# A change to a kernel

A Trainium2 kernel in raw Bass. Each change is traced through the code before it is run; then its result is given, and at the end why.

## The inputs

From the reference program:

~~~python
kernel_name = 'mk_flamingo_gated_d2_seqx_r4_f7f0a2'
~~~

The reference program's inputs, by name, type and shape:

~~~text
x: float32 [8, 256, 256]
ctx_1024: float32 [8, 120, 256]
mask_Bx1x1xS2_ff0: float32 [8, 1, 1, 120]
g_xattn: float32 [2]
g_ffn: float32 [2]
L0_xattn_Wq: float32 [256, 256]
L0_xattn_bq: float32 [256]
L0_xattn_Wk: float32 [256, 256]
L0_xattn_bk: float32 [256]
L0_xattn_Wv: float32 [256, 256]
L0_xattn_bv: float32 [256]
L0_xattn_Wo: float32 [256, 256]
L0_xattn_bo: float32 [256]
L0_ffn_router_w: float32 [256, 8]
L0_ffn_w_gate: float32 [8, 256, 688]
L0_ffn_w_up: float32 [8, 256, 688]
L0_ffn_w_down: float32 [8, 688, 256]
L1_xattn_Wq: float32 [256, 256]
L1_xattn_bq: float32 [256]
L1_xattn_Wk: float32 [256, 256]
L1_xattn_bk: float32 [256]
L1_xattn_Wv: float32 [256, 256]
L1_xattn_bv: float32 [256]
L1_xattn_Wo: float32 [256, 256]
L1_xattn_bo: float32 [256]
L1_ffn_router_w: float32 [8, 256]
L1_ffn_w1_all: float32 [8, 256, 256]
L1_ffn_w2_all: float32 [8, 256, 256]
~~~

## The kernel

This version passes the check below. Parts that the changes do not touch are left out, as marked.

~~~python
from contextlib import ExitStack
import concourse.bass as bass
from concourse import mybir
F32 = mybir.dt.float32
BF16 = mybir.dt.bfloat16
I32 = mybir.dt.int32
U32 = mybir.dt.uint32
ALU = mybir.AluOpType
ACT = mybir.ActivationFunctionType
X = mybir.AxisListType.X
P = 128
NEG = -1000000000.0
def need(eng, sem, value):
    if not isinstance(value, int) or value > 0:
        eng.wait_ge(sem, value)
def apart(eng, passed, *waits):
    for sem, v in waits:
        need(eng, sem, v)
    if any(not isinstance(v, int) for _, v in waits):
        eng.sem_inc(passed, 1)
def flamingo_kernel(nc, x, ctx_rows, mask, g_xattn, g_ffn, attn_w, attn_b, router_w, experts, out):
    NB, S, D = x.shape
    K = ctx_rows.shape[1]
# ... lines 24 to 26 left out
    KT = D // P
    NT = NB * S // P
    QT = S // P
    NU = NT
    Q4 = 32
    NE = router_w[0].shape[1]
    TOPK = 2
    HID = [experts[0][0].shape[2], experts[1][0].shape[2]]
    KD = [-(-h // P) for h in HID]
    ROWS = NT * P * TOPK
    EARLY = 5
    N1 = -(-(EARLY * NT * P // NB * TOPK - NE * (P - 1)) // P)
    HALF = P // 2
    most = {x: min(NE, (ROWS // P - x) * P // (HALF + 1)) for x in range(ROWS // P - NE + 1, ROWS // P + 1)}
    FULL = min(f for f in range(ROWS // P) if all(2 * max(x - f, 0) + n <= NE for x, n in most.items()))
    BLOCKS = FULL + NE
    NSEG = NE + 1
    F2 = FULL - N1
    LIST2 = 36
    REGION = NT * P + P
    DX = D + 2
    UPW = [2 * HID[0], HID[1]]
    EW = [KT * UPW[l] + KD[l] * D for l in range(2)]
# ... lines 50 to 58 left out
    with es:
        def sb(name, shape, dt=F32):
            return es.enter_context(nc.sbuf_tensor(name, shape, dt))
        def sem(name):
            return es.enter_context(nc.semaphore(name))
        x_sb = sb("x_sb", [P, NT, D])
        w_all = sb("w_all", [P, NE * EW[0]])
        w_att = sb("w_att", [P, 4, KT, D])
# ... lines 67 to 83 left out
        q_flat = sb("q_flat", [P, 2 * KT * 2 * S])
# ... lines 85 to 93 left out
        share = sb("share", [P, 3968])
# ... lines 95 to 104 left out
        hT = share[:, 1376:2144].rearrange("p (c n) -> p c n", c=6)
        xgT = share[:, 2144:2400].rearrange("p (k n) -> p k n", k=KT)
# ... lines 107 to 168 left out
        woff_i = sb("woff_i", [P, BLOCKS], I32)
# ... lines 170 to 187 left out
        jrow = sb("jrow", [P, N1])
        jrow_x = sb("jrow_x", [P, N1])
# ... lines 190 to 192 left out
        ps = es.enter_context(nc.psum_tensor("ps", [P, 8, 512], F32))
        L_x = [sem(f"x_loaded{i}") for i in range(4)]
        L_wk, L_wq, L_wv, L_wo = (sem(f"attn_w{n}_loaded") for n in "kqvo")
# ... lines 196 to 228 left out
        p_o = sem("o_psum")
        p_x2, p_lg, p_rk = (sem(n) for n in ("xn2T_psum", "logits_psum", "rank_psum"))
# ... lines 231 to 236 left out
        d_ct, d_rec, d_cn, d_c = (sem(n) for n in ("ctx_by_query", "reciprocal_ready", "ctx_divided", "cT_ready"))
# ... lines 238 to 245 left out
        d_l2 = sem("rest_blocks_step")
        d_cnt = sem("counts_ready")
        d_pad = sem("pad_rows_ready")
        d_top = sem("top_logits_shifted")
        d_m = sem("mask_split_step")
        d_tm = sem("top_max_ready")
        d_comb, d_c1 = (sem(n) for n in ("combined", "combine_step"))
# ... lines 253 to 258 stand in the diff
        g_z = sem("zeros_ready")
        d_bo = sem("bias_rows_step")
        g_id = sem("token_numbers_ready")
        d_e0 = sem("first_experts_ready")
        d_xid = sem("block_tokens_read")
        g_dest = sem("block_rows_ready")
# ... lines 265 to 283 left out
        def run_blocks(l, step):
            for j in range(BLOCKS):
                step(j, j % U3, j == 0, j == BLOCKS - 1)
        J0 = (0, BLOCKS)
        def loads(l, j):
            n = [sum(1 if i < FULL else 2 for i in range(j % NSEM, z, NSEM)) for z in (BLOCKS, j + 1)]
            return n[0] * l + n[1]
        def stored(l, j):
            return D_y[j % NSEM], 16 * (BLOCKS // NSEM * l + j // NSEM + 1)
        def block_x(l, j):
            return (xg, xg_ring)[l][:, j % UX[l], :]
        def block_y(l, j):
            return (y_sb, y_ring)[l][:, j % UX[l], :]
# ... lines 297 to 306 stand in the diff
            ups, down = experts[l][:-1], experts[l][-1]
            dst = slot[:, 0:KT * UPW[l]].rearrange("p (k n) -> p k n", k=KT)
            for i, w in enumerate(ups):
                pace(i)
                eng.dma_start(dst[:, :, i * HID[l]:(i + 1) * HID[l]],
                              w[bass.ds(e, 1), :, :].rearrange("e (k p) n -> p (e k) n", p=P)).then_inc(loaded, 16)
# ... lines 313 to 322 stand in the diff
        PAD_AT = (4, 6)
        def write_pad(eng, e):
            row = eng.value_load(pad_i[0:1, e:e + 1], min_val=0, max_val=NE * REGION - P)
            eng.dma_start(xs_dram[bass.ds(row, P), :], zrow).then_inc(D_pad, 16)
        @block.sync
        def _(sp):
            xv = x.rearrange("b (t p) d -> p (b t) d", p=P)
            def load_att(l, i, s):
                sp.dma_start(w_att[:, i, :, :], attn_w[l][i].rearrange("(k p) n -> p k n", p=P)).then_inc(s, 16)
            def load_wo(l):
                for m in range(2):
                    sp.dma_start(w_att[64 * m:64 * m + 64, 3, :, :],
                                 attn_w[l][3][P * m:P * m + P, :].rearrange("(h r) n -> r h n", h=2)).then_inc(L_wo, 16)
            def load_ctx(h):
                sp.dma_start(ctx_sb[0:K, 4 * h:4 * h + 4, :],
                             ctx_rows[4 * h:4 * h + 4, :, :].rearrange("b k d -> k b d")).then_inc(L_ctx[h], 16)
            load_ctx(0)
            sp.dma_start(x_sb[:, 0:2, :], xv[:, 0:2, :]).then_inc(L_x[0], 16)
            load_att(0, 1, L_wk)
            load_att(0, 0, L_wq)
            load_att(0, 2, L_wv)
# ... lines 344 to 346 left out
            load_ctx(1)
            load_wo(0)
# ... lines 349 to 356 left out
            for l in range(2):
                for e in range(NE - 1 if l == 0 else NE):
# ... lines 359 to 361 left out
                    def pace(i):
                        if i % 2 == 0:
                            sp.wait_ge(p_o, NU * l + min(2 * e + 1 + i // 2, NU - 3))
# ... lines 365 to 367 left out
                def load_block(j):
                    J, U = J0[l] + j, UX[l]
# ... lines 370 to 374 left out
                    row = sp.value_load(xrow_i[0:1, j:j + 1], min_val=0, max_val=NE * REGION)
                    n = P if j < FULL else HALF
                    sp.dma_start(block_x(l, j)[0:n, :], xs_dram[bass.ds(row, n), :]).then_inc(L_xg[j % NSEM], 16)
                    if j >= FULL:
                        row = sp.value_load(srow_i[0:1, j - FULL:j - FULL + 1], min_val=0, max_val=NE * REGION)
                        sp.dma_start(block_x(l, j)[HALF:P, :], xs_dram[bass.ds(row, HALF), :]).then_inc(L_xg[j % NSEM], 16)
# ... lines 381 to 384 left out
                if l == 0:
# ... lines 386 to 391 left out
                    for j in range(2, N1 - 5):
# ... lines 393 to 395 left out
                    for e in range(SP_PADS[0]):
                        load_block(N1 - 5 + e)
                        write_pad(sp, e)
                    load_block(N1 - 1)
                else:
                    for j in range(N1):
                        load_block(j)
                    sp.wait_ge(d_pad, 2)
                    sp.wait_ge(g_z, 4)
                    for e in range(SP_PADS[1]):
# ... lines 406 to 415 stand in the diff
                for b in range(EARLY, NB):
                    for t in range(2):
                        sp.wait_ge(*scattered(NB * l + b, t))
                sp.wait_ge(d_l2, LIST2 * l + 17)
# ... lines 420 to 429 stand in the diff
                for b in range(NB):
                    sp.dma_start(yg[:, b, :, :, :].rearrange("p t k d -> p t (k d)"),
                                 ys_dram[b * QT * P * TOPK:(b + 1) * QT * P * TOPK, :].rearrange(
                                     "(t p k) d -> p t (k d)", t=QT, k=TOPK)).then_inc(D_gl[b], 16)
            ov = out.rearrange("b (t p) d -> p b t d", p=P)
            for b in range(NB):
# ... lines 436 to 440 left out
        def _(g):
# ... lines 442 to 467 left out
            def late_consts():
# ... lines 469 to 478 left out
                ramp(thr_half[:], NT, HALF, HALF, 0).then_inc(C_g, 1)
                ramp(jrow[:], N1, 1, 0, 0).then_inc(C_g, 1)
                ramp(jrow_x[:], N1, P, -REGION, 0).then_inc(C_g, 1)
                ramp(tokid[:], NT, TOPK * P, 0, TOPK).then_inc(C_g, 1)
                ramp(spare[:], BLOCKS, P, ROWS, 1).then_inc(C_g, 1)
# ... lines 484 to 488 left out
            def part_consts():
                g.tensor_copy(ident_b[:], ident[:]).then_inc(C_sel, 1)
                g.tensor_copy(sel_sum[:], sel[:]).then_inc(C_sum, 1)
                for n in range(4):
                    for part in range(1, 3):
                        g.wait_ge(C_sum, 2 * n + part)
                        g.affine_select(out=sel_sum[:], in_=sel_sum[:], compare_op=ALU.not_equal, fill=-1.0,
                                        base=-Q4 * n - 4 * part, pattern=[[-1, 4]], channel_multiplier=1).then_inc(C_sum, 1)
                g.wait_ge(C_sum, 9)
                g.tensor_copy(sel_rows[:, :, :], sel_sum[:, :].unsqueeze(2).to_broadcast([P, 4, K])).then_inc(C_sel, 1)
            def rstd(mv, ve, out_, nm, ready, s_ve, s_pw, v_, s_out):
                g.tensor_scalar(nm, mv[0], -1.0, None, ALU.mult).then_inc(s_ve, 1)
# ... lines 501 to 504 left out
                g.tensor_tensor(nm, nm, out_, ALU.mult).then_inc(s_out, 1)
# ... lines 506 to 545 left out
            for l in range(2):
# ... lines 547 to 554 left out
                for u in range(NU):
                    b, even, nxt = at(u)
                    B, G = NB * l + b, NU * l + u
                    if even:
# ... lines 559 to 566 left out
                        if u == NU - 2:
                            g.wait_ge(p_o, G)
# ... lines 569 to 583 left out
                def up_done(j, n):
                    g.wait_ge(b_up, 4 * j + n if l == 0 else 4 * BLOCKS + j + 1)
# ... lines 586 to 624 left out
        def _(a):
# ... lines 626 to 636 left out
            for l in range(2):
# ... lines 638 to 654 left out
                def xnT_evac(B, bank):
                    a.wait_ge(p_xnT, B + 1)
                    need(a, p_q, 2 * B)
                    a.copy(xn1T[:, :, :], ps[:, bank, :].rearrange("p (k n) -> p k n", k=KT)).then_inc(a_xnT, 1)
# ... lines 659 to 667 left out
                def max_evac(G):
                    a.wait_ge(p_m, G + 1)
                    need(a, p_e, G)
                    a.copy(mT, ps[:, 0, 0:P]).then_inc(a_m, 1)
                def exp(G, h):
                    a.wait_ge(p_e, G + 1)
                    need(a, p_pv[h], G)
                    src = ps[0:K, 4 + 2 * h:6 + 2 * h, :]
                    dst = probs[0:K, h, :, :, :].rearrange("p g j q -> p g (j q)")
                    b = G % NU // 2
                    if l == 0:
                        a.activation(dst, src, ACT.Exp, bias=mask_col[0:K, b:b + 1]).then_inc(a_e[h], 1)
                    else:
                        a.activation(dst, src, ACT.Exp).then_inc(a_e[h], 1)
# ... lines 682 to 689 left out
                def x2_evac(G):
                    a.wait_ge(p_x2, G + 1)
                    need(a, p_lg, G)
                    a.copy((xn2T_last if G % NU >= NU - 2 else xn2T)[:, :, :],
# ... lines 694 to 751 left out
                    if l == 1 and not even and b + 4 < NB:
                        weigh(b + 4, 0)
                G1 = G0 + NU - 1
                def last_pad(n):
                    a.wait_ge(d_pad, l + 1)
                    a.wait_ge(g_z, 2 * l + 2)
                    write_pad(a, SP_PADS[l] + n)
# ... lines 759 to 774 stand in the diff
                        last_pad(j - PAD_AT[0])
# ... lines 776 to 782 stand in the diff
                def y_evac(j):
                    a.wait_ge(b_y, BLOCKS + j + 1)
                    if j >= RING:
                        a.wait_ge(*stored(1, j - RING))
                    a.copy(block_y(1, j), ps[:, 6, 0:D]).then_inc(e_y, 1)
                def blk1(j, u, first, last):
                    a.wait_ge(b_up, 4 * BLOCKS + j + 1)
                    a.wait_ge(e_h, 2 * BLOCKS + j - 1)
                    a.activation(act_pair[:, j % 2, :], ps[:, j % 2, 0:HID[1]], ACT.Relu).then_inc(e_act, 1)
                    if j >= 1:
                        hT_evac(j - 1)
                    if j >= 2:
                        y_evac(j - 2)
# ... lines 796 to 805 left out
                    if last:
                        hT_evac(j)
                        y_evac(j - 1)
                        y_evac(j)
                run_blocks(l, (blk0, blk1)[l])
        @block.vector
        def _(v):
            v.memset(mask_f, 0.0).then_inc(C_mf, 1)
            v.memset(cumb[:], 0.0)
            def first_consts():
# ... lines 816 to 820 left out
                v.tensor_scalar(qs[:, :], emask[:, :], 0.25, None, ALU.mult).then_inc(C_qs, 1)
                v.wait_ge(C_qs, 1)
            def query_bias(l):
                v.wait_ge(*((L_qk, 32) if l == 0 else (L_small1, 48)))
                v.tensor_tensor(bq4[:, l, :, :], bq[:, l, :].unsqueeze(2).to_broadcast([P, KT, 2]),
                                qs[:, :].unsqueeze(1).to_broadcast([P, KT, 2]), ALU.mult).then_inc(C_q, 1)
            def split_mask(piece):
                a, z = ((0, 2), (2, 4), (4, NB))[piece]
                part_f, part_hi, at_ = mask_f[:, a:z, :], mask_hi[:, a:z, :], 6 * piece
# ... lines 830 to 832 left out
                v.tensor_scalar(part_f, part_f, mk[:, 0:1], -NEG, ALU.mult, ALU.mult).then_inc(d_m, 1)
                v.wait_ge(d_m, at_ + 1)
                for part in range(1, 3):
                    v.tensor_copy(part_hi, part_f).then_inc(d_m, 1)
                    v.wait_ge(d_m, at_ + 2 * part)
                    v.scalar_tensor_tensor(out=part_f, in0=part_hi, scalar=mk[:, 1:2] if part == 1 else sel[:, 2:3], in1=part_f,
                                           op0=ALU.mult, op1=ALU.add).then_inc(d_m, 1)
                    v.wait_ge(d_m, at_ + 2 * part + 1)
                v.tensor_copy(mask3[:, a:z, :], part_f).then_inc(d_m, 1)
            def split_bias(l):
                v.tensor_scalar(bo[:, :], bo[:, :], mk[:, 0:1], -0.25, ALU.mult, ALU.mult).then_inc(d_bo, 1)
                v.wait_ge(d_bo, 5 * l + 1)
                for part in range(1, 3):
                    v.tensor_copy(bo_rows[:, :], bo[:, :]).then_inc(d_bo, 1)
                    v.wait_ge(d_bo, 5 * l + 2 * part)
                    v.scalar_tensor_tensor(out=bo[:, :], in0=bo_rows[:, :], scalar=mk[:, 1:2] if part == 1 else sel[:, 2:3],
                                           in1=bo[:, :], op0=ALU.mult, op1=ALU.add).then_inc(d_bo, 1)
                    v.wait_ge(d_bo, 5 * l + 2 * part + 1)
                v.tensor_copy(bo_rows[:, :], bo[:, :]).then_inc(C_bo, 1)
            for l in range(2):
# ... lines 853 to 862 left out
                def combine(L, b):
                    v.wait_ge(D_gl[b], 16 * (L + 1))
                    for k in range(TOPK):
                        for t in range(2):
# ... lines 867 to 869 left out
                            v.scalar_tensor_tensor(out=xt, in0=yg[:, b, t, k, :], scalar=wcomb[:, 2 * b + t, k:k + 1],
                                                   in1=xt, op0=ALU.mult, op1=ALU.add).then_inc(d_comb if k else d_c1, 1)
# ... lines 872 to 890 left out
                def divide(G):
                    for h in range(2):
                        v.wait_ge(p_pv[h], G + 1)
                    v.transpose(ctx_q[:, 0:4 * P], ps[:, 4, :]).then_inc(d_ct, 1)
                    v.wait_ge(d_ct, G + 1)
# ... lines 896 to 898 left out
                    v.tensor_tensor(ctx_n.rearrange("p (n e d) -> p e n d", n=8, e=2),
                                    ctx_q[:, :].rearrange("p (e r) -> p e r", e=2)[:, :, 0:8 * Q4].rearrange(
                                        "p e (n c) -> p e n c", n=8)[:, :, :, 0:DH],
                                    recT[:, :, :].unsqueeze(3).to_broadcast([P, 2, 8, DH]), ALU.mult).then_inc(d_cn, 1)
# ... lines 903 to 905 left out
                def residual(G):
                    qt = G % 2
                    v.wait_ge(p_o, G + 1)
                    xt = x_sb[:, G % NU, :]
                    v.scalar_tensor_tensor(out=xt, in0=out_psum(G), scalar=tg[:, l:l + 1], in1=xt,
                                           op0=ALU.mult, op1=ALU.add).then_inc(d_o, 1)
# ... lines 912 to 916 left out
                def logits_copy(G, bank):
                    v.wait_ge(p_lg, G + 1)
# ... lines 919 to 949 left out
                def slots(B):
                    v.wait_ge(d_rk, B + 1)
                    v.tensor_tensor(prod[:, :, :, :], onehot[:, :, :, :],
                                    rk[:, :, :].unsqueeze(2).to_broadcast([P, 2, TOPK, NE]), ALU.mult).then_inc(d_r2, 1)
# ... lines 954 to 966 left out
                def list_full(part):
                    F = 14 * l
                    if part == 0:
# ... lines 970 to 976 left out
                        v.tensor_tensor(full_c, lower[:, 0:NE, 0:NE], full_n.unsqueeze(1).to_broadcast([P, NE, NE]), ALU.mult).then_inc(d_l1, 1)
# ... lines 978 to 980 left out
                        v.tensor_tensor(full_j, jrow[:, :].unsqueeze(2).to_broadcast([P, N1, NE]),
                                        full_at.unsqueeze(1).to_broadcast([P, N1, NE]), ALU.is_ge).then_inc(d_l1, 1)
                        v.tensor_scalar(full_u, full_at, -1.0, float(N1), ALU.mult, ALU.add).then_inc(d_l1, 1)
                        v.wait_ge(d_l1, F + 5)
                        v.tensor_reduce(be[:, 0:N1], full_j, X, ALU.add).then_inc(d_l1, 1)
                        v.wait_ge(d_l1, F + 6)
                        v.scalar_tensor_tensor(out=used[:, :], in0=full_u, scalar=0.0, in1=full_n, op0=ALU.max, op1=ALU.min).then_inc(d_l1, 1)
                    if part == 1:
                        v.wait_ge(d_l1, F + 7)
                        v.tensor_tensor(full_j, full_j, full_at.unsqueeze(1).to_broadcast([P, N1, NE]), ALU.mult).then_inc(d_l1, 1)
                        v.wait_ge(d_l1, F + 8)
                        v.scalar_tensor_tensor(out=seg_row[:, 0:NE], in0=used[:, :], scalar=float(P), in1=eR[:, :],
                                               op0=ALU.mult, op1=ALU.add).then_inc(d_l1, 1)
# ... lines 994 to 996 left out
                        v.scalar_tensor_tensor(out=full_t, in0=full_x, scalar=-float(P), in1=jrow_x[:, :],
                                               op0=ALU.mult, op1=ALU.add).then_inc(d_l1, 1)
                        v.wait_ge(d_l1, F + 12)
                        v.scalar_tensor_tensor(out=xrow_i[:, 0:N1], in0=be[:, 0:N1], scalar=float(REGION), in1=full_t,
                                               op0=ALU.mult, op1=ALU.add).then_inc(d_l1, 1)
                        v.tensor_scalar(woff_i[:, 0:N1], be[:, 0:N1], float(EW[l]), None, ALU.mult).then_inc(d_l1, 1)
                def x_evac(j):
                    J, rows = J0[l] + j, block_x(l, j)
                    w = J % RING
                    v.wait_ge(b_x, J + 1)
                    if j == 0:
                        v.wait_ge(d_l1, 14 * (l + 1))
                    need(v, g_dest, J - RING + 1)
                    v.scalar_tensor_tensor(out=xid[:, w:w + 1], in0=rows[:, D + 1:D + 2], scalar=be[:, j:j + 1],
                                           in1=rows[:, D:D + 1], op0=ALU.not_equal, op1=ALU.add).then_inc(d_xid, 1)
                    need(v, b_up, 4 * j if l == 0 else 4 * BLOCKS + j)
                    v.tensor_copy(xgT[:, :, :], ps[:, 2 if j == 0 else 7, 0:KT * P].rearrange("p (k n) -> p k n", k=KT)).then_inc(e_x, 1)
# ... lines 1014 to 1038 left out
                if l == 0:
                    v.wait_ge(L_mcol, 16)
                    v.tensor_scalar(mask_col[0:K, :], mask_col[0:K, :], NEG, None, ALU.mult).then_inc(C_v, 2)
# ... lines 1042 to 1087 left out
                def list_rest(part):
# ... lines 1089 to 1102 left out
                    if part == 1:
                        v.wait_ge(d_l2, F + 3)
                        v.tensor_tensor(rest_c, lower[:, :, :], rest_len.unsqueeze(1).to_broadcast([P, NE, NE]),
                                        ALU.mult).then_inc(d_l2, 1)
# ... lines 1107 to 1110 left out
                    if part == 2:
                        v.wait_ge(d_l2, F + 6)
                        v.tensor_scalar(rest_u, rest_at[:, 0:NE], -1.0, float(F2), ALU.mult, ALU.add).then_inc(d_l2, 1)
# ... lines 1114 to 1116 left out
                        v.scalar_tensor_tensor(out=seg_off[:, 1:NSEG + 1], in0=rest_at, scalar=-float(P), in1=seg_row[:, :],
                                               op0=ALU.mult, op1=ALU.add).then_inc(d_l2, 1)
# ... lines 1119 to 1126 left out
                    if part == 4:
                        v.wait_ge(d_l2, F + 12)
                        v.tensor_reduce(be[:, N1:FULL], cmp, X, ALU.add).then_inc(d_l2, 1)
                        v.wait_ge(d_l2, F + 13)
                        v.tensor_tensor(cmp, cmp, rest_d.unsqueeze(1).to_broadcast([P, F2, NSEG]), ALU.mult).then_inc(d_l2, 1)
                        v.wait_ge(d_l2, F + 14)
                        v.tensor_reduce(rest_x, cmp, X, ALU.add).then_inc(d_l2, 1)
                    if part == 5:
                        v.wait_ge(d_l2, F + 15)
                        v.scalar_tensor_tensor(out=xrow_i[:, N1:FULL], in0=rest_j, scalar=float(P), in1=rest_x,
                                               op0=ALU.mult, op1=ALU.add).then_inc(d_l2, 1)
                        v.wait_ge(d_l2, F + 16)
                        v.tensor_scalar(woff_i[:, N1:FULL], be[:, N1:FULL], float(NE), float(EW[l]),
                                        ALU.min, ALU.mult).then_inc(d_l2, 1)
                        v.wait_ge(d_l2, F + 17)
                        v.scalar_tensor_tensor(out=seg_half[:, 0:NE], in0=used2, scalar=float(P), in1=seg_row[:, 0:NE],
                                               op0=ALU.mult, op1=ALU.add).then_inc(d_l2, 1)
# ... lines 1144 to 1151 left out
                    if part == 7:
# ... lines 1153 to 1155 left out
                        v.tensor_tensor(rest_c, lower[:, :, :], rest_len.unsqueeze(1).to_broadcast([P, NE, NE]),
                                        ALU.mult).then_inc(d_l2, 1)
                        v.wait_ge(d_l2, F + 23)
                        v.tensor_reduce(rest_at[:, 0:NE], rest_c, X, ALU.add).then_inc(d_l2, 1)
                    if part == 8:
# ... lines 1161 to 1163 left out
                        v.scalar_tensor_tensor(out=srow_i[:, :], in0=rest_len, scalar=float(HALF), in1=seg_half[:, 0:NE],
                                               op0=ALU.mult, op1=ALU.add).then_inc(d_l2, 1)
                        v.wait_ge(d_l2, F + 26)
                        v.scalar_tensor_tensor(out=seg_off[:, 1:NSEG + 1], in0=rest_at, scalar=-float(HALF), in1=seg_half[:, :],
                                               op0=ALU.mult, op1=ALU.add).then_inc(d_l2, 1)
# ... lines 1169 to 1176 left out
                    if part == 10:
                        v.wait_ge(d_l2, F + 30)
                        v.tensor_reduce(be[:, FULL:BLOCKS], cmp_h, X, ALU.add).then_inc(d_l2, 1)
                        v.wait_ge(d_l2, F + 31)
                        v.tensor_scalar(woff_i[:, FULL:BLOCKS], be[:, FULL:BLOCKS], float(NE), float(EW[l]),
                                        ALU.min, ALU.mult).then_inc(d_l2, 1)
                        v.wait_ge(d_l2, F + 32)
                        v.tensor_tensor(cmp_h, cmp_h, rest_d.unsqueeze(1).to_broadcast([P, NE, NSEG]), ALU.mult).then_inc(d_l2, 1)
                    if part == 11:
# ... lines 1186 to 1188 left out
                        v.scalar_tensor_tensor(out=xrow_i[:, FULL:BLOCKS], in0=j_h, scalar=float(HALF), in1=x_h,
                                               op0=ALU.mult, op1=ALU.add).then_inc(d_l2, 1)
                        v.wait_ge(d_l2, F + 35)
                        v.tensor_scalar(be[HALF:P, FULL:BLOCKS], iota8[HALF:P, :], 1.0, None, ALU.add).then_inc(d_l2, 1)
# ... lines 1193 to 1198 left out
                def top_weights():
# ... lines 1200 to 1203 left out
                    v.scalar_tensor_tensor(out=zsum[:, :], in0=zsum[:, :], scalar=1e-6 if l == 0 else 0.0, in1=wcomb[:, :, 0],
                                           op0=ALU.mult, op1=ALU.add).then_inc(C_v, 1)
# ... lines 1206 to 1208 left out
                    v.tensor_scalar(zsum[:, :], zsum[:, :], tg[:, 2 + l:3 + l], None, ALU.mult).then_inc(C_v, 1)
                    v.wait_ge(C_v, 2 + 6 * l + 5)
                    v.tensor_tensor(wcomb[:, :, :], top8[:, :, 0:TOPK], zsum[:, :].unsqueeze(2).to_broadcast([P, NT, TOPK]),
                                    ALU.mult).then_inc(C_v, 1)
                    v.wait_ge(C_v, 2 + 6 * l + 6)
                def y_evac(j):
                    v.wait_ge(b_y, j + 1)
                    if j >= U3:
                        v.wait_ge(*stored(0, j - U3))
                    if j == 0:
                        v.wait_ge(d_c, NU)
                    v.tensor_copy(block_y(0, j), ps[:, 6, 0:D]).then_inc(e_y, 1)
# ... lines 1221 to 1226 left out
                def beside0(j):
                    if j == 0:
                        route2(B1 - 1)
                        logits_copy(G1 - 1, LAST_LOGITS[l][1])
                    if j == 1:
                        logits_copy(G1, LAST_LOGITS[l][2])
                        route1(B1)
                        top_shift()
                    if j == 2:
                        route2(B1)
                        counts_done()
                    if 3 <= j <= 8:
                        list_rest(2 * (j - 3))
                        list_rest(2 * (j - 3) + 1)
                def beside1(j):
# ... lines 1242 to 1254 left out
                        counts_done()
                    if 6 <= j <= 8:
                        list_rest(2 * (j - 6))
                        list_rest(2 * (j - 6) + 1)
                    if j == 9:
                        top_shift()
                    if 10 <= j <= 15:
# ... lines 1262 to 1291 stand in the diff
                def blk1(j, u, first, last):
                    if not last:
                        if j + 1 == N1:
                            v.wait_ge(d_l2, LIST2 + 17)
                        if j + 1 == FULL:
# ... lines 1297 to 1303 stand in the diff
                if l == 0:
                    top_weights()
            for b in range(NB):
                combine(1, b)
        @block.tensor
        def _(t):
            t.wait_ge(C_id, 2)
            for l in range(2):
# ... lines 1312 to 1318 left out
                def k_proj(h, m):
                    t.wait_ge(a_ctx, 4 * l + 2 * h + 2)
                    for k in range(KT):
                        i = t.matmul(ps[:, BANK_K[l][h][m], 0:4 * K], w_att[:, 1, k, m * P:(m + 1) * P],
# ... lines 1323 to 1325 left out
                def v_proj(B, bank):
                    b = B % NB
                    t.wait_ge(a_ctx, 4 * l + 2 * (b // 4) + 2)
                    for k in range(KT):
                        i = t.matmul(ps[0:K, bank, 0:D], ctxT[:, k, b, :], w_att[:, 2, k, :], start=(k == 0), stop=(k == KT - 1))
                    i.then_inc(p_v, 1)
                def x_t(B, bank):
                    t.wait_ge(a_xn1, B + 1)
                    for k in range(KT):
                        for q in range(QT):
                            i = t.transpose(ps[:, bank, k * S + q * P:k * S + (q + 1) * P], xn1[:, q, k * P:(k + 1) * P], ident[:, :])
                    i.then_inc(p_xnT, 1)
                def q_proj(B, m, bank):
                    t.wait_ge(a_xnT, B + 1)
                    for k in range(KT):
                        i = t.matmul(ps[:, bank, 0:S], w_att[:, 0, k, m * P:(m + 1) * P], xn1T[:, k, :],
# ... lines 1342 to 1390 left out
                def out_proj(G):
# ... lines 1392 to 1394 left out
                    t.matmul(out_psum(G), ones[:, :], bo_rows[:, :], start=False, stop=True).then_inc(p_o, 1)
# ... lines 1396 to 1401 left out
                def route(G, bank):
# ... lines 1403 to 1406 left out
                    i.then_inc(p_lg, 1)
# ... lines 1408 to 1431 left out
                if l == 0:
# ... lines 1433 to 1439 left out
                    t.wait_ge(L_wk, 16)
# ... lines 1441 to 1443 left out
                    t.wait_ge(L_wq, 16)
                    for m in range(KT):
                        q_proj(B0, m, (3, 1)[m])
                    t.wait_ge(L_wv, 16)
# ... lines 1448 to 1456 left out
                else:
                    t.wait_ge(e_x, BLOCKS)
                    t.wait_ge(e_y, BLOCKS)
                    ctx_t(0)
                    ctx_t(1)
                    t.wait_ge(L_wk, 32)
# ... lines 1463 to 1467 left out
                    t.wait_ge(L_wv, 32)
# ... lines 1469 to 1473 left out
                    t.wait_ge(L_wq, 32)
# ... lines 1475 to 1491 left out
                for u in range(NU):
# ... lines 1493 to 1510 left out
                    if u >= 1:
                        t.wait_ge(d_ct, G)
# ... lines 1513 to 1551 left out
                    if u == NU - 1:
# ... lines 1553 to 1555 left out
                        first_off = t.value_load(woff_i[0:1, 0:1], min_val=EW[l], max_val=NE * EW[l])
# ... lines 1557 to 1572 left out
                def up(j, off):
                    t.wait_ge(e_x, J0[l] + j + 1)
                    for n, (bank, col, w) in enumerate(UP[l]):
                        if l == 0:
                            need(t, e_h, 2 * j - 1 + n // 2) if n % 2 else need(t, e_act, 2 * j - 1 + n // 2)
                        else:
                            t.wait_ge(e_act, 2 * BLOCKS + j - 1)
                            bank = j % 2
                        if l == 0 and n == 3 and j in (1, 3):
                            t.wait_ge(d_rk, B1 + j // 2)
                        if l == 0 and n == 3 and j == 2:
                            t.wait_ge(d_lg, G1 + 1)
                        for k in range(KT):
                            r = P if j < FULL else HALF
                            i = t.matmul(ps[0:r, bank, 0:w], xgT[:, k, 0:r], w_all[:, bass.ds(off + (k * UPW[l] + col - EW[l]), w)],
                                         start=(k == 0), stop=(k == KT - 1))
                            if j >= FULL:
                                at_ = (j - FULL) * EW[l] + k * UPW[l] + col
# ... lines 1591 to 1605 stand in the diff
                                t.wait_ge(a_x2, G1 + 1)
                        n = min(P, HID[0] - at_)
                        i = t.transpose(ps[0:n, 4 + c // 4, (c % 4) * P:(c % 4 + 1) * P], h_sb[:, at_:at_ + n], ident[:, :])
# ... lines 1609 to 1624 stand in the diff
                    for c, _, r in DOWN[l]:
                        n = P if j < FULL else HALF
                        h = hT[0:r, c + KD[1] * (j % 2) * l, :]
                        i = t.matmul(ps[0:n, 6, 0:D], h[:, 0:n],
                                     w_all[0:r, bass.ds(off + (KT * UPW[l] + c * D - EW[l]), D)],
                                     start=(c == 0), stop=(c == KD[l] - 1))
                        if j >= FULL:
                            at_ = (j - FULL) * EW[l] + KT * UPW[l] + c * D
                            i = t.matmul(ps[HALF:P, 6, 0:D], h[:, HALF:P], w_all[0:r, at_:at_ + D],
                                         start=(c == 0), stop=(c == KD[l] - 1))
                    i.then_inc(b_y, 1)
                def weights(j):
                    if j == N1:
                        t.wait_ge(d_l2, LIST2 * l + 17)
                    if j == FULL:
                        t.wait_ge(d_l2, LIST2 * (l + 1))
                    return t.value_load(woff_i[0:1, j:j + 1], min_val=EW[l], max_val=NE * EW[l])
# ... lines 1642 to 1648 stand in the diff
                    if j == 1:
                        last_ranks(B1 - 1)
                        route(G1 - 1, LAST_LOGITS[l][1])
                    if j == 2:
# ... lines 1653 to 1659 stand in the diff
                        t.wait_ge(d_lg, G1 - 1)
                    if j == 1:
                        t.wait_ge(e_hTv, 1)
                        x2_t(G1)
                    if not last:
                        block_t(j + 1)
                    if not first:
                        down(j - 1, offs[j - 1])
                    if last:
                        h_t0(j)
                        down(j, offs[j])
                def blk1(j, u, first, last):
                    offs[j] = weights(j) if j else first_off
                    up(j, offs[j])
                    if j == 0:
                        x2_t(G1 - 1)
                    if not last:
# ... lines 1677 to 1681 left out
                    if j >= 2:
                        down(j - 2, offs[j - 2])
# ... lines 1684 to 1694 left out
                    if last:
                        h_t1(j)
                        down(j - 1, offs[j - 1])
                        down(j, offs[j])
                run_blocks(l, (blk0, blk1)[l])
# ... lines 1700 to 1709 left out
    I = {k: np.asarray(v) for k, v in inputs.items()}
# ... lines 1711 to 1727 left out
~~~

## The check

Each version is built for the chip and then run in the instruction-level simulator with its race detector on. The run must end, and the outputs must be finite and agree with the reference within bounds. A version can fail by a data race, a semaphore race, a deadlock, NaN or inf, wrong values, a read of memory that it has not written, or a refusal by the build. The simulator fills memory that was never written with NaN and refuses most reads of bytes that still belong to an earlier tile. The race detector takes semaphore waits and drains, with what follows from them, as order. Queue order serves between TensorE's matmuls and transposes, except in the row-tile case below; on another engine it does not order a compute instruction's write after an earlier compute instruction's read, whatever the distance. It also counts as data races, when nothing orders them, two engines on one PSUM bank and 32-partition quadrant, reads included; two matmuls from different row tiles of one tiling mode into one bank and quadrant; and two Pool instructions in which different Q7 cores both read or both write the same 16 partitions, the cores being counted from each operand's start partition. A wait on an engine's compute instruction covers its earlier compute instructions. Most reads of SBUF or PSUM bytes last written under another tensor's name are refused, padding included.

## Change 1, to the kernel above

~~~diff
--- before.py
+++ after.py
@@ -253,6 +253,7 @@
         a_wy, g_sum = (sem(n) for n in ("results_weighted", "results_added"))
         g_ve2, g_pw2, g_rs2, g_ve1, g_pw1, g_rs1 = (sem(n) for n in (
             "vareps2", "power2", "rstd2_ready", "vareps1", "power1", "rstd1_ready"))
+        a_stage = sem("weights_staged")
         f_exp = sem("top_exp_ready")
         b_x, b_up, b_h, b_hT, b_y = (sem(n) for n in ("blkT_psum", "up_psum", "h_used", "hT_psum", "y_psum"))
         e_x, e_act, e_hT, e_hTv, e_y, e_h = (sem(n) for n in ("blkT_ready", "act_ready", "hT_ready_a", "hT_ready_v", "y_ready", "h_ready"))
@@ -297,10 +298,24 @@
         def scattered(B, t):
             return D_sc[B % NB][t], 32 * (B // NB + 1)
         UP = [[(0, 0, 344), (1, HID[0], 344), (2, 344, 344), (3, HID[0] + 344, 344)], [(0, 0, HID[1])]]
-        REST = (HID[0] - P) // (KD[0] - 1)
-        DOWN = [[(0, 0, P)] + [(c, P + (c - 1) * REST, REST) for c in range(1, KD[0])],
+        REST = HID[0] - (KD[0] - 1) * P
+        LAST_K = HALF + REST
+        DOWN = [[(c, c * P, P if c < KD[0] - 1 else LAST_K) for c in range(KD[0])],
                 [(c, c * P, P) for c in range(KD[1])]]
-        assert DOWN[0][-1][1] + REST == HID[0] and REST < P
+        assert KD == [6, 2] and REST <= HALF and HID[1] == KD[1] * P
+        WS0 = (4, BLOCKS)
+        def by_weights(l, j):
+            return WS0[l] <= j < FULL
+        def by_tokens(l, j):
+            return len([i for i in range(j) if not by_weights(l, i)])
+        OLD0 = by_tokens(0, BLOCKS)
+        act_w = share[:, 0:KD[0] * P]
+        stage_gate = w_att[:, 0:2, :, :].rearrange("p a k n -> p (a k n)").rearrange("p (k n) -> p k n", k=KT)
+        stage_up = w_att[:, 2:4, :, :].rearrange("p a k n -> p (a k n)").rearrange("p (k n) -> p k n", k=KT)
+        stage_end = q_flat[:, 1008:1008 + KT * 3 * P].rearrange("p (k n) -> p k n", k=KT)
+        assert 1008 + KT * 3 * P <= 2 * KT * 2 * S - DX
+        def set_bank(j, n):
+            return 3 * ((j - WS0[0]) % 2) + n
         def load_expert(eng, l, e, pace):
             loaded = L_last if l == 0 and e == NE - 1 else L_exp
             slot = w_all[:, bass.ds(e * EW[l], EW[l])]
@@ -313,10 +328,11 @@
             dst = slot[:, KT * UPW[l]:EW[l]].rearrange("p (c n) -> p c n", c=KD[l])
             pace(2 if l == 0 else 1)
             if l == 0:
-                eng.dma_start(dst[:, 0, :], down[bass.ds(e, 1), 0:P, :].rearrange("e p n -> p (e n)")).then_inc(loaded, 16)
+                eng.dma_start(dst[:, 0:KD[0] - 1, :], down[bass.ds(e, 1), 0:HID[0] - REST, :].rearrange(
+                    "e (c p) n -> p (e c) n", p=P)).then_inc(loaded, 16)
                 pace(3)
-                eng.dma_start(dst[0:REST, 1:KD[0], :],
-                              down[bass.ds(e, 1), P:HID[0], :].rearrange("e (c p) n -> p (e c) n", p=REST)).then_inc(loaded, 16)
+                eng.dma_start(dst[0:LAST_K, KD[0] - 1, :],
+                              down[bass.ds(e, 1), HID[0] - LAST_K:HID[0], :].rearrange("e p n -> p (e n)")).then_inc(loaded, 16)
             else:
                 eng.dma_start(dst, down[bass.ds(e, 1), :, :].rearrange("e (c p) n -> p (e c) n", p=P)).then_inc(loaded, 16)
         SP_PADS = (NE // 2, NE // 2 + 1)
@@ -406,10 +422,6 @@
                         write_pad(sp, e)
                 if l == 0:
                     sp.dma_start(xs_dram[NE * REGION:NE * REGION + P, :], zrow).then_inc(D_pad, 16)
-                    load_att(1, 1, L_wk)
-                    load_att(1, 0, L_wq)
-                    load_att(1, 2, L_wv)
-                    load_wo(1)
                     sp.dma_start(bv[:, :], v_b.unsqueeze(0).to_broadcast([P, D])).then_inc(L_b1, 16)
                     sp.dma_start(bo[:, :], o_b.unsqueeze(0).to_broadcast([P, D])).then_inc(L_b1, 16)
                 sp.wait_ge(D_pad, 16 * (NE * (l + 1) + 1))
@@ -420,10 +432,15 @@
                 for j in range(N1, FULL):
                     load_block(j)
                 sp.wait_ge(d_l2, LIST2 * (l + 1))
-                if l == 0:
-                    load_ctx(0)
-                    load_ctx(1)
                 for j in range(FULL, BLOCKS):
+                    if l == 0 and j == FULL + 3:
+                        sp.wait_ge(b_up, 4 * FULL)
+                        load_ctx(0)
+                        load_ctx(1)
+                        load_att(1, 1, L_wk)
+                        load_att(1, 0, L_wq)
+                        load_att(1, 2, L_wv)
+                        load_wo(1)
                     load_block(j)
                 for j in range(BLOCKS - NSEM, BLOCKS):
                     sp.wait_ge(*stored(l, j))
@@ -759,16 +776,64 @@
                 def top_exp():
                     a.wait_ge(d_top, l + 1)
                     a.activation(top8[:, :, :], top8[:, :, :], ACT.Exp).then_inc(f_exp, 1)
-                def blk0(j, u, first, last):
+                def stage_weights(j, part, off):
+                    src = w_all[:, bass.ds(off - EW[0], KT * UPW[0])].rearrange("p (k g n) -> p k g n", k=KT, g=2)
+                    first = j == WS0[0]
+                    if part == 0:
+                        a.wait_ge(*((p_o, NU) if first else (b_up, 4 * (j - 1) + 1)))
+                        a.copy(stage_gate[:, :, :], src[:, :, 0, 0:4 * P]).then_inc(a_stage, 1)
+                    if part == 1:
+                        a.wait_ge(*((p_o, NU) if first else (b_up, 4 * (j - 1) + 2)))
+                        a.copy(stage_up[:, :, :], src[:, :, 1, 0:4 * P]).then_inc(a_stage, 1)
+                    if part == 2:
+                        a.wait_ge(*((p_lg, NU) if first else (b_up, 4 * (j - 1) + 4)))
+                        for k in range(KT):
+                            end = stage_end[:, k, :]
+                            a.copy(end.rearrange("p (g n) -> p g n", g=3)[:, 0:3:2, :], src[:, k, :, 4 * P:5 * P])
+                            i = a.copy(end[:, P:2 * P].rearrange("p (g n) -> p g n", g=2)[:, :, 0:REST], src[:, k, :, 5 * P:5 * P + REST])
+                        i.then_inc(a_stage, 1)
+                def stage_offset(j):
+                    if j == N1:
+                        a.wait_ge(d_l2, 17)
+                    return a.value_load(woff_i[0:1, j:j + 1], min_val=EW[0], max_val=NE * EW[0])
+                def gates_by_weights(j):
+                    more = j + 1 < FULL
+                    if more:
+                        off = stage_offset(j + 1)
+                    a.wait_ge(b_up, 4 * j + 1)
+                    a.wait_ge(e_h, 2 * j - 1)
+                    a.activation(act_w[:, 0:4 * P], ps[:, set_bank(j, 0), :], ACT.Silu).then_inc(e_act, 1)
+                    if more:
+                        stage_weights(j + 1, 0, off)
+                        stage_weights(j + 1, 1, off)
+                    a.wait_ge(b_up, 4 * j + 4)
+                    a.wait_ge(e_h, 2 * j)
+                    if j == WS0[0]:
+                        a.wait_ge(b_hT, 2 * by_tokens(0, j))
+                    a.activation(act_w[:, 4 * P:5 * P], ps[:, set_bank(j, 2), 0:P], ACT.Silu)
+                    a.activation(act_w[HALF:LAST_K, 5 * P:6 * P], ps[0:REST, set_bank(j, 2), P:2 * P],
+                                 ACT.Silu).then_inc(e_act, 1)
+                    if more:
+                        stage_weights(j + 1, 2, off)
+                def gates_by_tokens(j):
                     for q in range(2):
                         a.wait_ge(b_up, 4 * j + 2 * q + 1)
                         need(a, e_h, 2 * j - 1 + q)
                         a.activation(act_sb[:, 344 * q:344 * q + 344], ps[:, 2 * q, 0:344], ACT.Silu).then_inc(e_act, 1)
                     if j < 2:
                         x2_evac(G1 - 1 + j)
-                    a.wait_ge(b_hT, 2 * j + 1)
+                    a.wait_ge(b_hT, 2 * by_tokens(0, j) + 1)
                     need(a, b_y, j)
                     a.copy(hT[:, 0:4, :], ps[:, 4, 0:4 * P].rearrange("p (c n) -> p c n", c=4)).then_inc(e_hT, 1)
+                def blk0(j, u, first, last):
+                    if by_weights(0, j):
+                        gates_by_weights(j)
+                    else:
+                        gates_by_tokens(j)
+                    if j + 1 == WS0[0]:
+                        off = stage_offset(j + 1)
+                        for part in range(3):
+                            stage_weights(j + 1, part, off)
                     if first:
                         ln2_apply(G1)
                     if 0 <= j - PAD_AT[0] < NE - SP_PADS[0]:
@@ -776,7 +841,7 @@
                     if last:
                         top_exp()
                 def hT_evac(j):
-                    a.wait_ge(b_hT, 2 * BLOCKS + j + 1)
+                    a.wait_ge(b_hT, 2 * OLD0 + by_tokens(1, j) + 1)
                     need(a, b_y, BLOCKS + j - 1)
                     a.copy(hT[:, KD[1] * (j % 2):KD[1] * (j % 2) + KD[1], :],
                            ps[:, 4, 0:HID[1]].rearrange("p (c n) -> p c n", c=KD[1])).then_inc(e_hT, 1)
@@ -1262,30 +1327,53 @@
                         list_rest(j - 4)
                     if j == 12:
                         top_weights()
+                def next_x(j):
+                    if j + 1 == N1:
+                        v.wait_ge(d_l2, 17)
+                    if j + 1 == FULL:
+                        v.wait_ge(d_l2, LIST2)
+                    x_evac(j + 1)
+                def by_weights0(j):
+                    next_x(j)
+                    v.wait_ge(e_act, 2 * j + 1)
+                    v.wait_ge(b_up, 4 * j + 2)
+                    v.wait_ge(b_y, j)
+                    v.tensor_tensor(hT[:, 0:4, :], act_w[:, 0:4 * P].rearrange("p (c n) -> p c n", c=4),
+                                    ps[:, set_bank(j, 1), :].rearrange("p (c n) -> p c n", c=4), ALU.mult).then_inc(e_h, 1)
+                    v.wait_ge(e_act, 2 * j + 2)
+                    v.wait_ge(b_up, 4 * j + 4)
+                    v.tensor_tensor(hT[:, 4, :], act_w[:, 4 * P:5 * P], ps[:, set_bank(j, 2), 2 * P:3 * P], ALU.mult)
+                    v.tensor_tensor(hT[HALF:LAST_K, 5, :], act_w[HALF:LAST_K, 5 * P:6 * P], ps[HALF:LAST_K, set_bank(j, 2), P:2 * P],
+                                    ALU.mult).then_inc(e_h, 1)
+                    y_evac(j - 1)
+                    beside0(j)
                 def blk0(j, u, first, last):
+                    if by_weights(0, j):
+                        by_weights0(j)
+                        return
                     if first:
                         logits_copy(G1 - 2, LAST_LOGITS[l][0])
                         route1(B1 - 1)
+                    if j == FULL:
+                        v.wait_ge(e_h, 2 * FULL)
                     for q in range(2):
                         v.wait_ge(e_act, 2 * j + q + 1)
                         v.wait_ge(b_up, 4 * j + 2 * q + 2)
-                        need(v, b_hT, 2 * j)
+                        need(v, b_hT, 2 * by_tokens(0, j))
                         v.tensor_tensor(h_sb[:, 344 * q:344 * q + 344], act_sb[:, 344 * q:344 * q + 344],
                                         ps[:, 2 * q + 1, 0:344], ALU.mult).then_inc(e_h, 1)
                     if first:
                         residual(G1)
                     if not last:
-                        if j + 1 == N1:
-                            v.wait_ge(d_l2, 17)
-                        if j + 1 == FULL:
-                            v.wait_ge(d_l2, LIST2)
-                        x_evac(j + 1)
+                        next_x(j)
                     if not first:
                         y_evac(j - 1)
-                    v.wait_ge(b_hT, 2 * j + 2)
+                    v.wait_ge(b_hT, 2 * by_tokens(0, j) + 2)
                     need(v, b_y, j)
                     v.tensor_copy(hT[:, 4, :], ps[:, 5, 0:P])
-                    v.tensor_copy(hT[0:REST, 5, :], ps[0:REST, 5, P:2 * P]).then_inc(e_hTv, 1)
+                    if first:
+                        v.memset(hT[0:HALF, 5, :], 0.0)
+                    v.tensor_copy(hT[HALF:LAST_K, 5, :], ps[0:REST, 5, P:2 * P]).then_inc(e_hTv, 1)
                     if last:
                         y_evac(j)
                     beside0(j)
@@ -1297,7 +1385,7 @@
                             v.wait_ge(d_l2, 2 * LIST2)
                         x_evac(j + 1)
                     v.wait_ge(e_act, 2 * BLOCKS + j + 1)
-                    v.wait_ge(b_hT, 2 * BLOCKS + j - 1)
+                    v.wait_ge(b_hT, 2 * OLD0 + j - 1)
                     v.tensor_tensor(h_pair[:, j % 2, :], act_pair[:, j % 2, :], act_pair[:, j % 2, :], ALU.mult).then_inc(e_h, 1)
                     beside1(j)
                 run_blocks(l, (blk0, blk1)[l])
@@ -1591,15 +1679,36 @@
                                 i = t.matmul(ps[HALF:P, bank, 0:w], xgT[:, k, HALF:P], w_all[:, at_:at_ + w],
                                              start=(k == 0), stop=(k == KT - 1))
                         i.then_inc(b_up, 1)
+                def up_by_weights(j):
+                    t.wait_ge(e_x, j + 1)
+                    t.wait_ge(e_act, 2 * j - 2)
+                    t.wait_ge(e_h, 2 * j - 2)
+                    def chunk(n, at_, stage, c):
+                        for k in range(KT):
+                            i = t.matmul(ps[:, set_bank(j, n), at_ * P:(at_ + 1) * P], stage[:, k, c * P:(c + 1) * P], xgT[:, k, :],
+                                         start=(k == 0), stop=(k == KT - 1))
+                        return i
+                    t.wait_ge(a_stage, 3 * (j - WS0[0]) + 1)
+                    for c in range(4):
+                        i = chunk(0, c, stage_gate, c)
+                    i.then_inc(b_up, 1)
+                    t.wait_ge(a_stage, 3 * (j - WS0[0]) + 2)
+                    for c in range(4):
+                        i = chunk(1, c, stage_up, c)
+                    i.then_inc(b_up, 1)
+                    t.wait_ge(a_stage, 3 * (j - WS0[0]) + 3)
+                    chunk(2, 0, stage_end, 0)
+                    chunk(2, 1, stage_end, 1).then_inc(b_up, 1)
+                    chunk(2, 2, stage_end, 2).then_inc(b_up, 1)
                 def h_t0(j):
                     t.wait_ge(e_h, 2 * j + 2)
                     if j == 0:
                         t.wait_ge(d_ct, NU)
-                    need(t, e_hT, j)
+                    need(t, e_hT, by_tokens(0, j))
                     for c, at_, _ in DOWN[0]:
                         if c == 4:
                             i.then_inc(b_hT, 1)
-                            need(t, e_hTv, j)
+                            need(t, e_hTv, by_tokens(0, j))
                             if j == 0:
                                 t.wait_ge(d_o, G1 + 1)
                             if j == 1:
@@ -1609,16 +1718,17 @@
                     i.then_inc(b_hT, 1)
                 def h_t1(j):
                     t.wait_ge(e_h, 2 * BLOCKS + j + 1)
-                    t.wait_ge(e_hT, BLOCKS + j)
-                    if j == 0:
-                        t.wait_ge(d_ct, 2 * NU)
+                    t.wait_ge(e_hT, OLD0 + by_tokens(1, j))
                     for c in range(KD[1]):
                         i = t.transpose(ps[:, 4, c * P:(c + 1) * P], h_pair[:, j % 2, c * P:(c + 1) * P], ident[:, :])
                     i.then_inc(b_hT, 1)
                 def down(j, off):
-                    t.wait_ge(e_hT, J0[l] + j + 1)
-                    if l == 0:
-                        t.wait_ge(e_hTv, j + 1)
+                    if by_weights(l, j):
+                        t.wait_ge(e_h, 2 * j + 2 if l == 0 else 2 * BLOCKS + j + 1)
+                    else:
+                        t.wait_ge(e_hT, OLD0 * l + by_tokens(l, j) + 1)
+                    if l == 0 and not by_weights(0, j):
+                        t.wait_ge(e_hTv, by_tokens(0, j) + 1)
                     need(t, e_y, J0[l] + j)
                     if j == 0:
                         t.wait_ge(*((d_lg, G1) if l == 0 else (a_x2, G1)))
@@ -1642,7 +1752,7 @@
                 offs = {}
                 def blk0(j, u, first, last):
                     offs[j] = weights(j) if j else first_off
-                    if not first:
+                    if not first and not by_weights(0, j - 1):
                         h_t0(j - 1)
                     if j == OTHERS:
                         t.wait_ge(L_last, 64)
@@ -1653,7 +1763,10 @@
                         route(G1, LAST_LOGITS[l][2])
                     if j == 3:
                         last_ranks(B1)
-                    up(j, offs[j])
+                    if by_weights(0, j):
+                        up_by_weights(j)
+                    else:
+                        up(j, offs[j])
                     if j == 0:
                         x2_t(G1 - 1)
                         out_proj(G1)
~~~

### Trace

1. Hunks in order.
 - Semaphore `a_stage` is added.
 - `REST` and `DOWN` change; `LAST_K`, `by_weights`, `by_tokens`, `OLD0`, `act_w` (in `share`), `stage_gate`/`stage_up` (in `w_att`), `stage_end` (in `q_flat`) and `set_bank` are new.
 - `load_expert` lays the layer 0 down weights out anew.
 - SP moves `load_att`, `load_wo` and `load_ctx` to `j == FULL + 3`.
 - ScalarE stages weights and splits `blk0`; `hT_evac` counts anew.
 - VectorE gets `next_x`, `by_weights0` and a memset of `hT`.
 - TensorE gets `up_by_weights`; `h_t0`, `h_t1` and `down` count by tokens; `h_t1` loses its `d_ct` wait.

2. Numbers. The expert shapes give `HID[0]` = 688 and `HID[1]` = 256, so `KD` = [6, 2], `REST` = 48 and `LAST_K` = 112. D = 256 and KT = 2 fit the `hT` and `xgT` widths. Taking NB = 8, S = 256 and NE = 8 gives N1 = 13, FULL = 28 and BLOCKS = 36. Blocks 4 to 27 go by weights: 24 of them, so `OLD0` = 12. `by_weights(1, j)` is never true, since 36 <= j < 28 is empty.

3. Do the down weights still match `hT`? Chunks 0 to 4 take rows 0..639. Chunk 5 takes `HID[0] - LAST_K` = 576 to 687 in rows 0..111, so rows 64..111 are hidden 640..687 and rows 0..63 repeat 576..639. The repeats must meet zeros. `v.memset(hT[0:HALF, 5, :], 0.0)` writes them in block 0, before the copy that increments `e_hTv`, and `down(0)` waits `e_hTv` 1. Later chunk 5 writes touch only `hT[HALF:LAST_K, 5, :]`. Four DMAs still add 64.

4. Are the staged columns right? The source view is [P, 2, 2, 688]. `stage_gate` takes gate 0..511 and `stage_up` up 0..511; each holds 2*512 floats, exactly two planes of `w_att`. In `stage_end`, groups 0 and 2 take gate and up 512..639; the middle group takes 48 gate columns at 0 and 48 up columns at 64. Columns 48..63 and 112..127 of the middle group are not staged, yet `chunk(2, 1, stage_end, 1)` loads all 128 as the stationary operand. Could that be NaN? Those columns affect only output partitions 48..63 and 112..127. ScalarE reads `ps[0:REST, ...]` and VectorE `ps[HALF:LAST_K, ...]`, so they reach nothing. The bytes are in `q_flat`, the query storage of the attention; its writers are left out, so full coverage is not visible. The sizes suggest that queries fill it.

5. Operand rules: 48 partitions go from start 0 to start 64 on ScalarE and VectorE, both quadrant starts within range. The VectorE product has one PSUM input, as the Trainium skill's PSUM page requires at most. Each chunk is a closed two-matmul group in its own columns. That page says a first matmul clears bits, not data, so finished chunks keep their sums.

6. PSUM reuse on entry. Block 4 uses banks 0..2. `up_by_weights(4)` waits `e_act` and `e_h` only to 6, yet block 3's readers of banks 0..3 reach 8. Is bank 0 still being read? `blk0(4)` first runs `h_t0(3)`, whose `t.wait_ge(e_h, 2 * j + 2)` is 8, and VectorE reached that after `e_act` 8. Ordered. Block 5 uses banks 3..5; `down(3)`, issued earlier, waits `e_hT` 4 and `e_hTv` 4, so banks 4 and 5 are evacuated. The rank and logits reads were waited at blocks 2 and 3.

7. A middle trip, block 6: banks 0..2 again, with waits `e_act` 10 and `e_h` 10, block 4's last. Within a block ScalarE reads bank n=0 after `b_up` 4j+1 while TensorE writes n=1; bank n=2 is read by ScalarE after 4j+4 and by VectorE only after `e_act` 2j+2. No two engines meet in one bank.

8. Exit: block 27 uses banks 3..5. `up(28)` waits `e_act` 55 for bank 0, `e_h` 55 for bank 1, `e_act` 56 for bank 2 and `e_h` 56 for bank 3. Every one follows its last reader. `h_t0(28)` waits `e_h` 58 before banks 4 and 5.

9. Counts. A weights block increments `b_up` four times, `e_act` twice and `e_h` twice, as before. Layer 0 now gives `b_hT` 24, `e_hT` 12 and `e_hTv` 12; layer 1 starts at `2 * OLD0` and `OLD0`. `h_pair` reuse at j waits 24+j-1, meaning transpose j-2 done. These agree. Waits in the unseen parts cannot be checked.

10. `act_w` covers `share[:, 0:768]`; where `act_sb` and `h_sb` stand is left out. Block 4's first write waits `e_h` 7, which would not cover the q=1 read of `act_sb` (`e_h` 8). `b_up` 17 comes from TensorE after its `e_h` 8, so it is ordered. The second write adds `b_hT` 8 for `h_sb` readers. On return, `v.wait_ge(e_h, 2 * FULL)` orders VectorE's `h_sb` write after its own `act_w` reads.

11. Staging reuse: part 0 waits `b_up` 4(j-1)+1, part 1 4(j-1)+2, part 2 4(j-1)+4, each the previous reader. First use waits `p_o` NU, after the last output projection, and `p_lg` NU. SP reloads `w_att` after `b_up` 112, the last staged read. `stage_end` ends at 1776, under 1790. Which other views lie above 1008 in `q_flat` is left out.

12. Does ScalarE read `w_all` and `woff_i` after their writers? For block 4, `woff_i` follows `e_x` and thus `d_l1` 14, through `b_up`. Block 13 waits `d_l2` 17, the write of `woff_i[:, N1:FULL]`. `w_all`: TensorE's waits for the experts precede its `b_up`, save `L_last`, taken at `j == OTHERS`. Staging of block OTHERS can run ahead of that wait. It matters only if that very block belongs to the last expert, which needs a heavily skewed routing; blocks after it follow `b_up`. OTHERS itself is left out. This is a small remaining risk.

13. Deadlock? TensorE at j: `up(j)` needs `a_stage` of j, done by ScalarE at j-1 from `b_up` of j-1 and `e_h` 2(j-1), older blocks. `down(j-1)` needs `e_h` 2j, which needs `e_x`, `e_act` and `b_y` j-1, all from earlier work. At block 4 ScalarE stages after its `hT` copy, which needs only `h_t0(3)`. SP waits `b_up` 112 after issuing blocks through 30. No cycle.

14. The removed `d_ct` wait in `h_t1(0)`: bank 4 is read by VectorE's `divide`. The `e_h` wait is also on VectorE and covers earlier instructions there, provided the last `divide` precedes `blk1(0)`. The shown `blk1` has none before its increment; the unit loop is left out.

15. Weighing: no printed line breaks order, count or value. The riskiest accesses are the first `act_w` write, closed by `h_t0(3)` waiting `e_h` 8, and the unstaged columns of `stage_end`, which rest on queries filling `q_flat`, as is likely. The block OTHERS look-ahead and hidden aliases remain. The forecast is a pass.

Verdict before the run: it passes the check (chance of passing: 77 in 100).

### Result

The version passed the check. It also gave the right result on a Trainium2 chip.

## Why change 1 passed

A near version failed with a data race:

~~~text
RaceCondition: Single-core race (core 0)
WRITE(share) without proper synchronization with prior op READ(share) which is DVE instruction #613, but this WRITE is only synchronized with DVE instructions through #611.
Prior Instruction I-7438 : DVE TensorTensor out=[dt.float32@share_set+255968:[[3968, 48], [1, 128]]] in=[dt.float32@share_set+254592:[[3968, 48], [1, 128]], dt.float32@ps_set+264832:[[4096, 48], [1, 128]]] op=AluOpType.mult  update:S[h_ready]++1
[cut]
~~~

From that version to this one:

~~~diff
--- before.py
+++ after.py
@@ -1355,4 +1355,6 @@
                         logits_copy(G1 - 2, LAST_LOGITS[l][0])
                         route1(B1 - 1)
+                    if j == FULL:
+                        v.wait_ge(e_h, 2 * FULL)
                     for q in range(2):
                         v.wait_ge(e_act, 2 * j + q + 1)
~~~

The easiest place to break is the return from the weights form to the token form at block 28 (`FULL`).

In block 27 VectorE issues three products. The first increments `e_h` to 55. The second carries no increment. The third reads `act_w[HALF:LAST_K, 5 * P:6 * P]` and increments to 56.

At block 28 VectorE's first `h_sb` write waits `e_act` 57 and `b_up` 114. The gate behind `e_act` 57 needs only `e_h` 55, and the second matmul group behind `b_up` 114 also needs only `e_h` 55. `h_t0` is skipped for block 27. Those waits therefore cover the first product alone.

The near version's message fits. Its input offset 254592 is 64 * 3968 + 640, over 48 partitions: the third product's `act_w` read, DVE #613. Coverage ends at #611, the first of the three. The write itself is cut from the message and the view of `h_sb` is not printed, so it is likely the first `h_sb` write.

`v.wait_ge(e_h, 2 * FULL)` waits for 56, that product's completion. The rule comes from the check: outside TensorE, queue order does not order a compute instruction's write after an earlier compute instruction's read. Whether the missing wait would harm a chip was not run.

The trace in hindsight. Step 10 decided it: it named `v.wait_ge(e_h, 2 * FULL)` as what orders VectorE's `h_sb` write after its own `act_w` reads, the one line the near version lacks. It did not show why the other waits stop at `e_h` 55, and step 15 ranked the first `act_w` write above this place.



Steps 4, 9, 10, 11, 12 and 14 rested partly on left-out lines: the writers of `q_flat`, unseen waits, where `act_sb` and `h_sb` stand, aliases above 1008, the value of `OTHERS`, and the last `divide`. The pass settles them for the checked inputs only; the `OTHERS` look-ahead under skewed routing stays open.

To carry over. When a loop switches between two forms that reuse one buffer, recount at the switch which of an engine's own earlier reads the remaining waits cover; a skipped step such as `h_t0` can remove one, and VectorE's queue order does not count for a compute instruction's write after an earlier compute instruction's read in this check.
